# First-group start-up: loading and statistics of the first group in place, prologue scratch moved to other buffers, edge-halo copies taken from the halo buffer

A Trainium2 kernel in raw Bass, reviewed for correctness before it was run.

## The reference

~~~python
import numpy as np
import jax
import jax.numpy as jnp
def _softmax(x, axis=-1):
    return jax.nn.softmax(x, axis=axis)
def _gelu(x):
    return jax.nn.gelu(x, approximate=True)
def _silu(x):
    return jax.nn.silu(x)
def _sigmoid(x):
    return jax.nn.sigmoid(x)
def _layernorm(x, axis=-1, eps=1e-5):
    m = jnp.mean(x, axis=axis, keepdims=True)
    v = jnp.var(x, axis=axis, keepdims=True)
    return (x - m) / jnp.sqrt(v + eps)
def _scatter_add(tgt, idx, src, axis=0):
    return tgt.at[idx].add(src)
def _segment_sum(src, seg, n):
    return jax.ops.segment_sum(src, seg, n)
kernel_name = 'mk_conv_preact_d2_conv_nchw16_cb7268'
def setup_inputs(seed: int = 0):
    np.random.seed(seed)
    _w = jnp.asarray
    def _rec_inputs():
        import jax
        import jax.numpy as jnp
        _gk = jax.random.key(seed)
        x = -0.0001546 + 1 * jax.random.normal(jax.random.fold_in(_gk, 1), (1, 16, 2048, 2048), jnp.float32)
        return x
    x = _rec_inputs()
    def _L0_conv_setup():
        import jax, jax.numpy as jnp
        import numpy as np
        N, C, H, W = (2, 16, 2048, 2048)
        R, S = (6, 11)
        PAD_H, PAD_W = (5, 5)
        key = jax.random.key(seed)
        k1, k2 = jax.random.split(key)
        x = jax.random.normal(k1, (N, C, H, W), dtype=jnp.float32)
        weight = jax.random.normal(k2, (C, R, S), dtype=jnp.float32) * 0.1
        return {'x': x, 'weight': weight}
    _L0_conv_all = _L0_conv_setup()
    _L0_conv_in = {k: v for k, v in _L0_conv_all.items() if k in ('weight', )}
    del _L0_conv_all
    def _L1_conv_setup():
        import jax, jax.numpy as jnp
        import numpy as np
        key = jax.random.key(seed)
        ks = jax.random.split(key, 7)
        B, H, N = (2, 16, 2048)
        DIM = 64
        qk_dots = jax.random.normal(ks[0], (B, H, N, N), dtype=jnp.float32)
        W1 = jax.random.normal(ks[1], (1, DIM), dtype=jnp.float32) / 1.0
        b1 = jnp.zeros((DIM,), dtype=jnp.float32)
        W2 = jax.random.normal(ks[2], (DIM, DIM), dtype=jnp.float32) / np.sqrt(DIM)
        b2 = jnp.zeros((DIM,), dtype=jnp.float32)
        W3 = jax.random.normal(ks[3], (DIM, H), dtype=jnp.float32) / np.sqrt(DIM)
        b3 = jnp.zeros((H,), dtype=jnp.float32)
        return {'qk_dots': qk_dots, 'W1': W1, 'b1': b1, 'W2': W2, 'b2': b2, 'W3': W3, 'b3': b3}
    _L1_conv_all = _L1_conv_setup()
    _L1_conv_in = {k: v for k, v in _L1_conv_all.items() if k in ('W1', 'b1', 'W2', 'b2', 'W3', 'b3', )}
    del _L1_conv_all
    return {
        "x": x,
        "L0_conv_weight": _L0_conv_in["weight"],
        "L1_conv_W1": _L1_conv_in["W1"],
        "L1_conv_b1": _L1_conv_in["b1"],
        "L1_conv_W2": _L1_conv_in["W2"],
        "L1_conv_b2": _L1_conv_in["b2"],
        "L1_conv_W3": _L1_conv_in["W3"],
        "L1_conv_b3": _L1_conv_in["b3"],
    }
def reference(x, L0_conv_weight, L1_conv_W1, L1_conv_b1, L1_conv_W2, L1_conv_b2, L1_conv_W3, L1_conv_b3):
    import jax
    import jax.numpy as jnp
    def _L0_conv_ref(x, weight):
        import jax, jax.numpy as jnp
        import numpy as np
        N, C, H, W = (2, 16, 2048, 2048)
        R, S = (6, 11)
        PAD_H, PAD_W = (5, 5)
        causal_mask = jnp.tril(jnp.ones((H, W), dtype=bool))
        xm = jnp.where(causal_mask, x, jnp.zeros((), x.dtype))
        y = jax.lax.conv_general_dilated(xm, weight[:, None, :, :], window_strides=(1, 1), padding=((PAD_H, R - 1 - PAD_H), (PAD_W, S - 1 - PAD_W)), dimension_numbers=('NCHW', 'OIHW', 'NCHW'), feature_group_count=C)
        return jnp.where(causal_mask, y, jnp.zeros((), y.dtype))
    def _L1_conv_ref(qk_dots, W1, b1, W2, b2, W3, b3):
        import jax, jax.numpy as jnp
        import numpy as np
        n = qk_dots.shape[-1]
        dtype = qk_dots.dtype
        pos = jnp.arange(-n + 1, n, dtype=dtype)[:, None]
        h = jax.nn.relu(pos @ W1 + b1)
        h = jax.nn.relu(h @ W2 + b2)
        table = h @ W3 + b3
        idx = jnp.arange(n)[:, None] - jnp.arange(n)[None, :] + (n - 1)
        bias = table[idx]
        bias = jnp.transpose(bias, (2, 0, 1))
        return qk_dots + bias
    def _gn(v, G=8, eps=1e-5):
        B_, C_, H_, W_ = v.shape
        g = v.reshape(B_, G, C_ // G, H_, W_)
        m = jnp.mean(g, axis=(2, 3, 4), keepdims=True)
        s = jnp.var(g, axis=(2, 3, 4), keepdims=True)
        return ((g - m) / jnp.sqrt(s + eps)).reshape(v.shape)
    def _ln_c(v, eps=1e-6):
        m = jnp.mean(v, axis=1, keepdims=True)
        s = jnp.var(v, axis=1, keepdims=True)
        return (v - m) / jnp.sqrt(s + eps)
    def _ln_t(v, eps=1e-5):
        m = jnp.mean(v, axis=-1, keepdims=True)
        s = jnp.var(v, axis=-1, keepdims=True)
        return (v - m) / jnp.sqrt(s + eps)
    def _to_tokens(v):
        B_, C_, H_, W_ = v.shape
        return v.reshape(B_, C_, H_ * W_).transpose(0, 2, 1)
    def _from_tokens(t, like):
        B_, C_, H_, W_ = like.shape
        return t.transpose(0, 2, 1).reshape(B_, C_, H_, W_)
    x = x + _L0_conv_ref(_gn(x), L0_conv_weight)
    x = x + _L1_conv_ref(_gn(x), L1_conv_W1, L1_conv_b1, L1_conv_W2, L1_conv_b2, L1_conv_W3, L1_conv_b3)
    return x
_drawn_inputs = setup_inputs
def setup_inputs(seed=0):
    import zlib
    import numpy as np
    out = dict(_drawn_inputs(seed))
    spreads = {'L1_conv_b1': (0.0, 2.0), 'L1_conv_b2': (0.0, 2.0), 'L1_conv_b3': (0.0, 2.0)}
    factors = {'x': 8.0, 'L0_conv_weight': 38.509}
    for name, (base, spread) in spreads.items():
        noise = np.random.default_rng([zlib.crc32(name.encode()), seed]).standard_normal(out[name].shape)
        drawn = base * np.exp(spread * noise) if base else spread * noise
        out[name] = jnp.asarray(drawn.astype(out[name].dtype))
    for name, factor in factors.items():
        out[name] = (out[name] * factor).astype(out[name].dtype)
    return out
~~~

## The kernel before

This version passed the check below.

Parts that the change does not touch are left out, as marked.

~~~python
import concourse.bass as bass
from concourse import mybir
from contextlib import ExitStack
def preact_conv_kernel(nc, x, wflip, w1, b1, w2, b2, w3, b3, out):
    f32, f16, bf16 = mybir.dt.float32, mybir.dt.float16, mybir.dt.bfloat16
    ALU = mybir.AluOpType
    ACT = mybir.ActivationFunctionType
    AX = mybir.AxisListType
    _, CH, HH, WW = x.shape
    _, TR, TS = wflip.shape
    DIM = w2.shape[0]
    P, K, BW = 128, 4, 512
    CPG = 2
    G = CH // CPG
    NBAND = HH // (P * K)
    XC = P // K
    NPC = 4
    TIN = NPC * XC
    PADC = TS // 2
    TOUT = TIN - PADC
    STEP = TIN - 2 * PADC
    WC = XC + TS - 1
    NE = TR + K - 1
    ROWN = CPG * HH * WW
    EPS = 1e-5
    WSCALE = 256.0
    NB3 = 3
    AHEAD = 4
    def band_tiles(b):
        return -(-(BW * (b + 1) - TOUT) // STEP) + 1
    TILES = [(c, b, t) for c in range(CPG) for b in range(NBAND) for t in range(band_tiles(b))]
    NT = len(TILES)
    NTC = NT // CPG
    MAXT = band_tiles(NBAND - 1)
    is_diag = [STEP * t + TIN > BW * b for c, b, t in TILES]
    DIAG_BEFORE = [sum(is_diag[:n]) for n in range(NT + 1)]
    ND = DIAG_BEFORE[NT]
    EDGES = [(n, BW * (b + 1) - STEP * (t + 1)) for n, (c, b, t) in enumerate(TILES)
# ... lines 39 to 41 left out
    NEDGE = len(EDGES)
    LOWER = [(c, b, q) for c in range(CPG) for b in range(NBAND) for q in range(b + 1)]
    NL = len(LOWER)
    first_tile = {blk: next(n for n, (c, b, t) in enumerate(TILES)
                            if (c, b) == blk[:2] and STEP * t + TIN > BW * blk[2]) for blk in LOWER}
    last_tile = {blk: next(n for n, (c, b, t) in enumerate(TILES)
                           if (c, b) == blk[:2] and STEP * t + TOUT >= BW * (blk[2] + 1)) for blk in LOWER}
    def units_of(c, b, q0, q1):
        odd = (q1 - q0) % 2
        return ([(c, b, q0, 1, r, 2) for r in (0, 2)] if odd else []) + [
            (c, b, q, 2, r, 1) for q in range(q0 + odd, q1, 2) for r in range(K)]
    KEPT = [u for c in range(CPG) for u in [(c, 2, 0, 1, 0, 4), (c, 2, 1, 2, 0, 2), (c, 2, 1, 2, 2, 2),
                                            (c, 3, 0, 2, 0, 2), (c, 3, 0, 2, 2, 2), (c, 3, 2, 2, 0, 2), (c, 3, 2, 2, 2, 2)]]
    STREAM = [u for c in range(CPG) for b in range(NBAND)
              for u in (units_of(c, b, 0, b + 1) if b < 2 else []) + units_of(c, b, b + 1, NBAND)]
    NU = len(STREAM)
    NR = 2 * len(KEPT)
    first_use = lambda u: first_tile[u[:3]]
    A_EARLY = [(0, b, q, 1, r, 2) for b in range(2) for q in range(b + 1) for r in (0, 2)]
    A_STREAM = [u for c in range(CPG) for b in range(NBAND)
                for u in units_of(c, b, b + 1 if c == 0 and b < 2 else 0, NBAND)]
    NA = len(A_STREAM)
    N_ENTRIES = CPG * NBAND * NBAND * K
    NAB, NUB = 4, 4
    UPPER_PER_CH = NBAND * (NBAND - 1) // 2
    LO_ENTRIES = CPG * (NBAND * NBAND - UPPER_PER_CH) * K
    BIAS_LOAD, BIAS_SHIFT = {1: 43}, {1: 46}
    U_WINDOW = ((3, 41), (47, 87))
    A_LO, A_END = -16, 73
    U_WEIGHT = lambda n: 1.8 if n < 10 else 1.5 if n > 82 else 1.0
    U_ON_DVE = lambda n, u: n > 85 or (u % 2 == 1 if n > 78 or 36 < n < 42 else u % 4 == 3)
    NEXT_BIAS_LOAD = 89
    TRANSIT_LOAD = {1: {(0, 0): 24, (1, 0): 31, (1, 1): 37}, 0: {(0, 0): 54, (1, 0): 59, (1, 1): 63}}
    EARLY_STATS = (60, 62, 65, 67, 70, 72)
    W_LOAD, W_BUILD = {1: 10, 0: 55}, {1: 20, 0: 65}
# ... lines 77 to 79 left out
    FINISH_LO = STATS2 + 1
# ... lines 81 to 83 left out
    PIECES = []
# ... lines 85 to 94 left out
    NPIECE = len(PIECES)
    piece_end = {i: max(j for j, x in enumerate(PIECES) if x[1] == i) + 1 for i in range(NL)}
    spill_pos = {i: last_tile[LOWER[i]] + 2 for i in range(NL) if LOWER[i][1] < 2}
    def reload_pos(blk, h):
        return max(kept_pos[blk][h] + 3, min(kept_pos[blk][h] + 5, first_use(blk) - AHEAD - 4))
    KEPT_LEAD = 15
    kept_pos = {}
    for c in range(CPG):
        at = (FINISH_LO, BIAS_SHIFT[1] + 1)[c]
        for blk in KEPT:
            if blk[0] == c:
                at = max(at, first_use(blk) - KEPT_LEAD)
                hurry = first_use(blk) - AHEAD - at < 7
                kept_pos[blk] = (at, at if hurry else at + 1)
                at = kept_pos[blk][1] + 1
    def a_items(positions, s, n, do_a, do_next):
        at_start = isinstance(s, int) and s == 0 and n == 0
        now = [(s, a) for a, at in enumerate(positions) if at == n or (at_start and at < 0)]
        return (now if do_a else []) + [(s + 1, a) for a, at in enumerate(positions) if do_next and at == n - NT]
    def plan(do_a, do_b, do_c, on_dve=None):
        traffic = [0.0] * (NT + 8)
        lap = do_a and do_b and do_c
        def book(at, megabytes, over=2):
            for i in range(over):
                traffic[at + i] += megabytes / over
        for blk in KEPT:
            if do_c:
# ... lines 122 to 130 left out
        book(NEXT_BIAS_LOAD, 1.8 * do_b)
        def spread(count, megabytes, lo, hi, weight):
            around = lambda n: [traffic[i % NT] + (traffic[NT + i] if lap and 0 <= i < 8 else 0.0)
                                for i in range(n - 1, n + 2)]
# ... lines 135 to 169 left out
    STEADY = plan(True, True, True)
    on_dve = STEADY.on_dve
    u_before = [[sum(v == d for v in on_dve[:u]) for u in range(NU + 1)] for d in (False, True)]
    N_DVE, N_POOL = u_before[1][NU], u_before[0][NU]
    xv = x.rearrange("o c (b p k) w -> (o c) b p k w", p=P, k=K)
    ov = out.rearrange("o c (b p k) w -> (o c) b p k w", p=P, k=K)
    taps_dram = nc.dram_tensor("taps_scratch", [CH * TR, XC * WC], f32, kind="Internal").ap()
    taps_v = taps_dram.rearrange("(c r) (p j) -> c p r j", r=TR, j=WC)
    NPOS = 2 * HH
    bias_dram = nc.dram_tensor("bias_scratch", [CH, NPOS], f32, kind="Internal").ap()
    VLO = -(WW - 1)
    NV = BW * (NBAND - 1) + K - 1 - VLO + 1
    ctx = ExitStack()
    with ctx:
        def sb(name, shape, dt):
            return ctx.enter_context(nc.sbuf_tensor(name, shape, dt))
        def sem(name):
            return ctx.enter_context(nc.semaphore(name))
# ... lines 188 to 196 left out
        XT = sb("XT", [P, NB3, 2, NPC, P + 2], f16)
# ... lines 198 to 200 left out
        MLO = -STEP * (band_tiles(0) - 1) - (TIN - 1)
        MW = 728
# ... lines 203 to 209 left out
        wback = sb("wback", [P, CPG], f32)
        def col(t, i):
            return t[:, i:i + 1]
        wsc = sb("wsc", [P, CH, 2], f32)
# ... lines 214 to 218 left out
        w2s = sb("w2s", [DIM, DIM], f32)
        w3s = sb("w3s", [DIM, CH], f32)
        psT = [ctx.enter_context(nc.psum_tensor(f"psT{i}", [P, NPC, P], f32)) for i in range(NB3)]
        psY = [ctx.enter_context(nc.psum_tensor(f"psY{i}", [P, K, TIN], f32)) for i in range(NB3)]
        total = ctx.enter_context(nc.psum_tensor("total", [P, BW], f32))
        ones = sb("ones", [P, P], f32)
        junk = ctx.enter_context(nc.psum_tensor("junk", [P, BW], f32))
        def flat(t):
            return t[:, :, :].rearrange("p a b -> p (a b)")
        pos_in = flat(kept[(0, 3)])[0:DIM, 0:NPOS]
        h1 = flat(kept[(0, 3)])[0:DIM, NPOS:2 * NPOS]
        h2 = flat(kept[(1, 3)])[0:DIM, 0:NPOS]
        table = flat(kept[(1, 3)])[0:CH, NPOS:2 * NPOS]
        zeros = flat(kept[(0, 2)])[0:CH * TR, 0:XC * WC]
        wall = flat(kept[(1, 2)])[:, 0:CH * TR * TS]
        const_ready = sem("const_ready")
        small_loaded = sem("small_loaded")
        wall_loaded = sem("wall_loaded")
        zeros_ready = sem("zeros_ready")
        taps_zeroed = sem("taps_zeroed")
        taps_stored = sem("taps_stored")
        pos_ready = sem("pos_ready")
        h1_ready = sem("h1_ready")
        mlp2_done = sem("mlp2_done")
# ... lines 243 to 293 left out
        gn2_ready = sem("gn2_ready")
        def chan(g, c):
            return CPG * g + c
        def wait(eng, s, value):
            if not isinstance(value, int) or value > 0:
                eng.wait_ge(s, value)
        def wait_alone(eng, s, value):
            if not isinstance(value, int) or value > 0:
                eng.wait_ge(s, value)
                eng.nop(nofuse=True)
        def part(t, u, r=0, rows=None):
            c, b, q, nq, r0, nr = u
            return t[:, r0 + r:r0 + (r + rows if rows else nr), BW * q:BW * (q + nq)]
        def unit_of(t, i, u):
            return t[:, i, :, :].rearrange("p h w -> p (h w)").rearrange("p (r w) -> p r w", r=u[5])
        BIAS_KEPT = 1 - BW - VLO
# ... lines 310 to 322 left out
            stage(0, True, False, False, True)
            stage(1, True, True, False, True)
            for s in range(2, G - 1):
                stage(s, True, True, True, True)
            stage(G - 1, True, True, True, False)
            stage(G, False, True, True, False)
            stage(G + 1, False, False, True, False)
        @block.sync
        def _(sp):
            sp.dma_start(small[:, 0:1], w1.rearrange("o d -> d o")).then_inc(small_loaded, 16)
            sp.dma_start(small[:, 1:2], b1.rearrange("(d o) -> d o", o=1)).then_inc(small_loaded, 16)
            sp.dma_start(small[:, 2:3], b2.rearrange("(d o) -> d o", o=1)).then_inc(small_loaded, 16)
            sp.dma_start(small[0:CH, 3:4], b3.rearrange("(d o) -> d o", o=1)).then_inc(small_loaded, 16)
            sp.dma_start(w2s[:, :], w2).then_inc(small_loaded, 16)
            sp.dma_start(w3s[:, :], w3).then_inc(small_loaded, 16)
            wf = wflip.rearrange("c r s -> (c r s)")
            sp.dma_start(wall, wf.partition_broadcast(P)).then_inc(wall_loaded, 16)
            sp.wait_ge(zeros_ready, 1)
            sp.dma_start(taps_dram[:, :], zeros).then_inc(taps_zeroed, 16)
            sp.wait_ge(taps_zeroed, 16)
            sp.dma_start(bass.AP(taps_dram.tensor, 0, [[XC * WC, CH * TR], [WC + 1, XC], [1, TS]]),
                         bass.AP(wflip.tensor, 0, [[TS, CH * TR], [0, XC], [1, TS]])).then_inc(taps_stored, 16)
            def stage(s, do_a, do_b, do_c, do_next):
                p, ga, gb, gc = plan(do_a, do_b, do_c, on_dve), s, s - 1, s - 2
                if isinstance(s, int) and s == 1:
                    sp.wait_ge(table_ready, 8)
                    sp.dma_start(bias_dram[:, :], table).then_inc(table_stored, 16)
                    sp.wait_ge(table_stored, 16)
                    sp.wait_ge(scale_chain, 6)
                for n in range(NT):
                    for g, a in a_items(p.a_load, s, n, do_a, do_next):
                        u = A_STREAM[a]
                        wait_alone(sp, a_done, g * NA + (a - NAB + 1 if a >= NAB else 0))
                        sp.dma_start(unit_of(abuf, a % NAB, u), part(xv[chan(g, u[0]), u[1]], u)
                                     ).then_inc(a_loaded[a % NAB], 16)
                    if do_b:
                        load_transit(gb, 1, n)
                        if n == W_LOAD[1]:
                            load_taps(gb, 1)
                    if do_a and n == W_LOAD[0]:
                        load_taps(ga, 0)
                    if do_a:
                        load_transit(ga, 0, n)
                    if do_c:
                        for u in range(NU):
                            if p.u_load[u] == n:
                                c, b, q, nq = STREAM[u][:4]
                                wait_alone(sp, u_stored[u % NUB], 16 * (gc * (NU // NUB) + u // NUB))
                                spilled = q <= b
                                if spilled:
                                    for i in range(nq):
                                        wait_alone(sp, x1_spilled[(b, q + i)], 16 * (chan(gc, c) + 1))
                                src = (ov if spilled else xv)[chan(gc, c), b]
                                sp.dma_start(unit_of(ubuf, u % NUB, STREAM[u]), part(src, STREAM[u])
                                             ).then_inc(u_loaded[u % NUB], 16)
                        if n == BIAS_LOAD[1]:
                            load_bias(gc, 1)
                    if do_b:
                        for blk in KEPT:
                            for h in range(2):
                                if reload_pos(blk, h) == n:
                                    load_kept(gb, blk, h)
                        if n == NEXT_BIAS_LOAD:
                            load_bias(gb, 0)
            def load_kept(g, blk, h):
                c, b = blk[:2]
                half = blk[5] // 2
                wait_alone(sp, kept_stored[(blk, h)], 16 * g)
                sp.dma_start(part(kept[(c, b)], blk, half * h, half), part(xv[chan(g, c), b], blk, half * h, half)
                             ).then_inc(kept_loaded[blk], 16)
            def load_transit(g, c, n):
                for (b, q), at in TRANSIT_LOAD[c].items():
                    if at == n:
                        wait_alone(sp, x1_spilled[(b, q)], 16 * chan(g, c))
                        i = LOWER.index((1 - c, b, q))
                        wait_alone(sp, pieces_done, NPIECE * (g - 1 + c) + piece_end[i] if c or not isinstance(g, int) or g else 0)
                        sp.dma_start(transit[b][:, :, BW * q:BW * (q + 1)],
                                     xv[chan(g, c), b][:, :, BW * q:BW * (q + 1)]
                                     ).then_inc(x_loaded[(c, b, q)], 16)
            def load_taps(g, c):
                sp.wait_ge(taps_stored, 16)
                wait_alone(sp, w_built, chan(g, c))
                if isinstance(g, int) and g == 0 and c == 0:
                    sp.wait_ge(const_ready, 7)
# ... lines 407 to 409 left out
            def load_bias(g, c):
                wait_alone(sp, kept_done, g * NR + c * (NR // 2))
                for done, of in ((u_added, u_before[0]), (u_finished, u_before[1])):
                    wait_alone(sp, done, g * of[NU] + c * of[NU // 2])
                row = bias_dram[bass.ds(chan(g, c), 1), :]
                src = bass.AP(row.tensor, row.offset, [[K, P], [1, NV]])
                sp.dma_start(bias[:, :], src).then_inc(bias_loaded, 16)
            stages(stage)
        @block.scalar
        def _(act):
            act.wait_ge(small_loaded, 96)
            act.wait_ge(pos_ready, 1)
            act.wait_ge(const_ready, 7)
            nc.scalar.activation(h1, pos_in, ACT.Relu, bias=small[:, 1:2], scale=small[:, 0:1]).then_inc(h1_ready, 1)
            for j in range(NPOS // BW):
                cols = slice(j * BW, (j + 1) * BW)
                act.wait_ge(mlp2_done, j + 1)
                nc.scalar.activation(h2[:, cols], psT[j % 2][0:DIM, :, :].rearrange("p a b -> p (a b)"),
                                     ACT.Relu, bias=small[:, 2:3]).then_inc(h2_ready, 1)
                act.wait_ge(mlp3_done, j + 1)
                nc.scalar.activation(table[:, cols], psY[j % 2][0:CH, :, :].rearrange("p a b -> p (a b)"),
                                     ACT.Identity, bias=small[0:CH, 3:4]).then_inc(table_ready, 1)
            def norm(g, n):
                c, b, t = TILES[n]
                N = NT * g + n
                for q in range(b + 1):
                    if first_tile[(c, b, q)] == n:
                        if b < 2:
                            act.wait_ge(x_loaded[(c, b, q)], 16 * (chan(g, c) + 1))
                        for blk in KEPT:
                            if blk[:3] == (c, b, q):
                                act.wait_ge(kept_loaded[blk], 32 * (g + 1))
                wait(act, transposed, N - NB3 + 1)
                if n > 0 and is_diag[n - 1] and not is_diag[n]:
# ... lines 444 to 450 left out
                if rest:
                    last = nc.scalar.activation(to[:, :, whole, 0:rest], slot(c, b)[:, :, x0 + XC * whole:x0 + width],
                                                ACT.Identity, bias=col(normp, 1), scale=col(normp, 0))
                last.then_inc(diag_normed if is_diag[n] else xn_ready, 1)
            def split_hi(g, n):
                N = NT * g + n
                act.wait_ge(transposed, N + 1)
                wait(act, convolved, N - NB3 + 1)
                wait(act, halo_out, N - NB3 + 1)
                for e, _ in EDGES:
                    if n == e + NB3:
                        act.wait_ge(edge_copied, 16 * K * (NEDGE * g + edges_before(n)))
                nc.scalar.copy(XT[:, n % NB3, 0, :, 2:P + 2], psT[n % NB3][:, :, :]).then_inc(hi_ready, 1)
            def copy_edge(g, n, w):
                c, b, t = TILES[n]
                act.wait_ge(lo_ready, NT * g + n + 1)
                act.wait_ge(halo_zeroed, chan(g, c) + 1)
                piece_i, col = divmod(STEP, XC)
                for k in range(K):
                    act.dma_start(halo[XC * k:XC * k + w, t + 1, :, 0, :],
                                  XT[XC * k + col:XC * k + col + w, n % NB3, :, piece_i, P:P + 2]
                                  ).then_inc(edge_copied, 16)
            def piece(g, j):
                _, i, r, nr, c0, c1, done = PIECES[j]
                c, b, q = LOWER[i]
                act.wait_ge(evicted, NT * g + done + 1)
                if j == 0:
                    act.wait_ge(cur_ready, 2 * g + 2)
                    wait(act, squares_read, g)
                wait(act, pieces_done, NPIECE * g + j)
                nc.scalar.activation(junk[:, 0:nr * (c1 - c0)].rearrange("p (r c) -> p r c", r=nr),
                                     slot(c, b)[:, r:r + nr, BW * q + c0:BW * q + c1], ACT.Square,
                                     bias=col(cur, 3), accum_out=squares[:, j:j + 1]).then_inc(pieces_done, 1)
            def spill(g, i):
                c, b, q = LOWER[i]
# ... lines 486 to 495 left out
            def shift_bias(g, c, columns):
                act.wait_ge(bias_loaded, 16 * (chan(g, c) + 1))
                nc.scalar.activation(bias[:, 0:columns], bias[:, 0:columns], ACT.Identity, bias=col(outp, 1)
                                     ).then_inc(bias_shifted, 1)
# ... lines 500 to 504 left out
            def store_stream(g, u):
                c, b = STREAM[u][:2]
                of = u_before[on_dve[u]]
                act.wait_ge(u_finished if on_dve[u] else u_added, of[NU] * g + of[u] + 1)
                act.dma_start(part(ov[chan(g, c), b], STREAM[u]), unit_of(ubuf, u % NUB, STREAM[u])
                              ).then_inc(u_stored[u % NUB], 16)
            def stage(s, do_a, do_b, do_c, do_next):
                p, ga, gb, gc = plan(do_a, do_b, do_c, on_dve), s, s - 1, s - 2
                for n in range(NT):
# ... lines 514 to 522 left out
                    if n + AHEAD < NT:
                        if do_b:
                            norm(gb, n + AHEAD)
                    elif do_a:
                        if n + AHEAD == NT:
                            act.wait_ge(gn1_ready, 2 * ga + 2)
                        norm(ga, n + AHEAD - NT)
                    if do_b:
                        for e, w in EDGES:
                            if e == n:
                                copy_edge(gb, e, w)
                        for j in range(NPIECE):
                            if PIECES[j][0] == n:
                                piece(gb, j)
                        for i, at in spill_pos.items():
                            if at == n:
                                spill(gb, i)
                    if do_a and n == ROOT1:
                        act.wait_ge(s1_root, s * 2 + 1)
# ... lines 542 to 565 left out
            for s in x1_spilled.values():
                act.wait_ge(s, 16 * CH)
        @block.vector
        def _(dve):
            nc.vector.memset(zeros, 0.0).then_inc(zeros_ready, 1)
            dve.wait_ge(wall_loaded, 16)
            wv = wall.rearrange("p (c i) -> p c i", c=CH)
            hiw, low = squares[:, 0:CH], squares[:, CH:2 * CH]
            nc.vector.tensor_reduce(out=hiw, in_=wv, axis=AX.X, op=ALU.max).then_inc(scale_chain, 1)
            nc.vector.tensor_reduce(out=low, in_=wv, axis=AX.X, op=ALU.min).then_inc(scale_chain, 1)
            dve.wait_ge(scale_chain, 2)
            nc.vector.scalar_tensor_tensor(out=hiw, in0=low, scalar=-1.0, in1=hiw, op0=ALU.mult,
                                           op1=ALU.max).then_inc(scale_chain, 1)
            dve.wait_ge(scale_chain, 3)
            nc.vector.tensor_scalar(low, hiw, 1e-30, None, ALU.max).then_inc(scale_chain, 1)
            dve.wait_ge(scale_chain, 4)
            nc.vector.tensor_scalar(wsc[:, :, 1], low, 1.0 / WSCALE, None, ALU.mult).then_inc(scale_chain, 1)
            dve.wait_ge(scale_chain, 5)
            nc.vector.reciprocal(wsc[:, :, 0], wsc[:, :, 1]).then_inc(scale_chain, 1)
            def split_lo(g, n):
                N = NT * g + n
                dve.wait_ge(hi_ready, N + 1)
                nc.vector.tensor_tensor(XT[:, n % NB3, 1, :, 2:P + 2], psT[n % NB3][:, :, :],
                                        XT[:, n % NB3, 0, :, 2:P + 2], ALU.subtract).then_inc(lo_ready, 1)
            def evict(g, n):
                c, b, t = TILES[n]
                N = NT * g + n
# ... lines 593 to 596 left out
                if n % NTC == 0:
                    dve.wait_ge(wback_ready, chan(g, c) + 1)
                if is_diag[n]:
                    nc.vector.tensor_tensor(y, y, mask_at(b, t, c0, c1), ALU.mult).then_inc(conv_masked, 1)
                    dve.wait_ge(conv_masked, ND * g + DIAG_BEFORE[n] + 1)
                nc.vector.scalar_tensor_tensor(out=xs, in0=y, scalar=col(wback, c), in1=xs,
                                               op0=ALU.mult, op1=ALU.add, accum_out=sums[:, n:n + 1]
                                               ).then_inc(evicted, 1)
            def take_stats(u, row):
                c, b, q0, nq, r0, nr = u
                for q, r in [(q, r) for q in range(nq) for r in range(nr)]:
                    if q0 + q <= b:
                        e = ((c * (NBAND * (NBAND + 1) // 2) + b * (b + 1) // 2 + q0 + q) * K) + r0 + r
                    else:
                        up = sum(NBAND - 1 - bb for bb in range(b)) + q0 + q - b - 1
                        e = LO_ENTRIES + (c * UPPER_PER_CH + up) * K + r0 + r
                    last = nc.vector.bn_stats(entries[:, e, :], row(q, r))
                return last
            def stream_stats(g, a):
                uses = (NA - a % NAB + NAB - 1) // NAB
                if a == 0:
                    wait(dve, s1_chain, 11 * g - 8)
                dve.wait_ge(a_loaded[a % NAB], 16 * (g * uses + a // NAB + 1))
                take_stats(A_STREAM[a], lambda q, r: abuf[:, a % NAB, q + r, :]).then_inc(a_done, 1)
            def early_stats(g, i):
                c, b, q0, nq, r0, nr = A_EARLY[i]
                if r0 == 0:
                    dve.wait_ge(x_loaded[(c, b, q0)], 16 * (chan(g, c) + 1))
                take_stats(A_EARLY[i], lambda q, r: transit[b][:, r0 + r, BW * (q0 + q):BW * (q0 + q + 1)]
                           ).then_inc(early_done, 1)
            def inv_root(v, t, chain, base, root, g):
                dve.wait_ge(root, 2 * g + 2)
                nc.vector.reciprocal(t[:, 7:8], t[:, 6:7]).then_inc(chain, 1)
                dve.wait_ge(chain, base + 1)
                nc.vector.scalar_tensor_tensor(out=t[:, 8:9], in0=t[:, 7:8], scalar=t[:, 5:6], in1=t[:, 6:7],
                                               op0=ALU.mult, op1=ALU.add).then_inc(chain, 1)
                dve.wait_ge(chain, base + 2)
                nc.vector.tensor_scalar(t[:, 8:9], t[:, 8:9], 0.5, None, ALU.mult).then_inc(chain, 1)
                dve.wait_ge(chain, base + 3)
                nc.vector.reciprocal(t[:, 9:10], t[:, 8:9]).then_inc(chain, 1)
                dve.wait_ge(chain, base + 4)
            L1 = 11
            def stats1(g, part):
                base = g * L1
                if part == 0:
                    dve.wait_ge(a_done, NA * (g + 1))
                    dve.wait_ge(early_done, len(A_EARLY) * (g + 1))
                    nc.vector.memset(t1[:, 14:15], 0.0).then_inc(s1_chain, 1)
                    flat_e = entries[:, :, :].rearrange("p e s -> p (e s)")
                    nc.vector.bn_aggr(t1[:, 0:2], flat_e).then_inc(s1_chain, 1)
                    nc.vector.bn_aggr(nxt[:, 1:3], flat_e[:, LO_ENTRIES * 6:]).then_inc(s1_chain, 1)
                elif part == 1:
                    dve.wait_ge(s1_summed, 2 * g + 1)
                    nc.vector.tensor_scalar(col(nxt, 0), total[:, 0:1], 1.0 / P, None, ALU.mult).then_inc(s1_chain, 1)
                    dve.wait_ge(s1_chain, base + 4)
                    nc.vector.tensor_tensor(t1[:, 10:11], t1[:, 0:1], col(nxt, 0), ALU.subtract
# ... lines 653 to 660 left out
                else:
# ... lines 662 to 664 left out
                    dve.wait_ge(s1_chain, base + 11)
            def hand_over_norm(ga, gb):
                if gb is not None:
                    dve.wait_ge(diag_normed, ND * (gb + 1))
                nc.vector.tensor_copy(normp[:, 0:1], t1[:, 9:10]).then_inc(gn1_ready, 1)
                nc.vector.tensor_copy(normp[:, 1:2], t1[:, 11:12]).then_inc(gn1_ready, 1)
            def hand_over_sums(g):
                nc.vector.tensor_copy(cur[:, 0:3], nxt[:, :]).then_inc(cur_ready, 1)
                nc.vector.tensor_scalar(col(cur, 3), col(nxt, 0), -1.0, None, ALU.mult).then_inc(cur_ready, 1)
            NUP = float(CPG * UPPER_PER_CH * K * BW)
            L2 = 13
            def sum_tiles(g):
                dve.wait_ge(evicted, NT * (g + 1))
                nc.vector.tensor_reduce(out=t2[:, 0:1], in_=sums[:, :], axis=AX.X, op=ALU.add).then_inc(tiles_summed, 1)
            def stats2(g, part):
                base = g * L2
                def link(i, ins):
# ... lines 682 to 714 left out
            def build_weights(g, c):
# ... lines 716 to 721 left out
                nc.vector.tensor_scalar(wsplit[:, c, 0, :, :], wstage[:, :, :], sc, None, ALU.mult
                                        ).then_inc(w_hi_built, 1)
                dve.wait_ge(w_hi_built, chan(g, c) + 1)
                nc.vector.scalar_tensor_tensor(out=wsplit[:, c, 1, :, :], in0=wstage[:, :, :], scalar=sc,
                                               in1=wsplit[:, c, 0, :, :], op0=ALU.mult, op1=ALU.subtract
                                               ).then_inc(w_built, 1)
            def finish_kept(g, blk, h):
                c, b, q, nq, r0, nr = blk
                if h == 0:
                    if c == 0:
                        dve.wait_ge(bias_kept_shifted, g + 1)
                    else:
                        dve.wait_ge(bias_shifted, chan(g, c) + 1)
                v = part(kept[(c, b)], blk, nr // 2 * h, nr // 2)
                nc.vector.scalar_tensor_tensor(out=v, in0=v, scalar=col(outp, 0), in1=bias_at(blk, nr // 2 * h, nr // 2),
                                               op0=ALU.mult, op1=ALU.add).then_inc(kept_done, 1)
            def finish_stream(g, u):
                dve.wait_ge(bias_shifted, chan(g, STREAM[u][0]) + 1)
                dve.wait_ge(bias_kept_shifted, g + 1)
                dve.wait_ge(u_loaded[u % NUB], 16 * (g * (NU // NUB) + u // NUB + 1))
# ... lines 742 to 744 left out
            def stage(s, do_a, do_b, do_c, do_next):
                p, ga, gb, gc = plan(do_a, do_b, do_c, on_dve), s, s - 1, s - 2
                for n in range(NT):
# ... lines 748 to 768 left out
                            for h in range(2):
                                if kept_pos[blk][h] == n:
                                    finish_kept(gc, blk, h)
                        for u in range(NU):
                            if p.u[u] == n and on_dve[u]:
                                finish_stream(gc, u)
                    for g, a in a_items(p.a, s, n, do_a, do_next):
                        stream_stats(g, a)
                    if do_a:
                        if n in EARLY_STATS:
                            early_stats(ga, EARLY_STATS.index(n))
                        for part, at in enumerate(STATS1):
                            if at == n:
                                stats1(ga, part)
                        if n == W_BUILD[0]:
                            build_weights(ga, 0)
                        if n == HAND_OVER_NORM:
                            hand_over_norm(ga, gb if do_b else None)
                    if do_b and n == W_BUILD[1]:
                        build_weights(gb, 1)
            stages(stage)
        @block.gpsimd
        def _(pool):
            nc.gpsimd.iota(pos_in, pattern=[[1, NPOS]], base=-(HH - 1), channel_multiplier=0,
# ... lines 793 to 797 left out
            nc.gpsimd.memset(ones[:, :], 1.0).then_inc(const_ready, 1)
            pool.wait_ge(const_ready, 5)
            nc.gpsimd.affine_select(out=mask[:, :], in_=mask[:, :], pattern=[[1, MW]], compare_op=ALU.is_ge,
                                    fill=0.0, base=MLO, channel_multiplier=K).then_inc(const_ready, 1)
            nc.gpsimd.affine_select(out=ident[:, :], in_=ident[:, :], pattern=[[-1, P]], compare_op=ALU.not_equal,
                                    fill=1.0, base=0, channel_multiplier=1).then_inc(const_ready, 1)
            pool.wait_ge(const_ready, 7)
            def mask_tile(g, n):
                c, b, t = TILES[n]
                pool.wait_ge(diag_normed, ND * g + DIAG_BEFORE[n] + 1)
                v = xn[:, n % NB3, :, :, :]
                m = mask_at(b, t, 0, TIN)
                m = bass.AP(m.tensor, m.offset, [m.ap[0], [-XC, NPC], [1, K], [-1, XC]])
                nc.gpsimd.tensor_tensor(v, v, m, ALU.mult).then_inc(xn_ready, 1)
            def halo_from(g, n):
                c, b, t = TILES[n]
                N = NT * g + n
                if n % NTC == 0:
                    wait_alone(pool, halo_out, N)
                    nc.gpsimd.memset(halo[:, :, :, :, :], 0.0).then_inc(halo_zeroed, 1)
                    wait_alone(pool, halo_zeroed, chan(g, c) + 1)
                wait_alone(pool, convolved, N - NB3 + 1)
                for e, _ in EDGES:
                    if n > e and (c, t) == (TILES[e][0], TILES[e][2] + 1):
                        wait_alone(pool, edge_copied, 16 * K * (NEDGE * g + edges_before(n)))
                nc.gpsimd.tensor_copy(XT[:, n % NB3, :, :, 0:2], halo[:, t, :, :, :]).then_inc(halo_in, 1)
            def halo_to(g, n):
                c, b, t = TILES[n]
                N = NT * g + n
                wait_alone(pool, halo_in, N + 1)
                wait_alone(pool, lo_ready, N + 1)
                nc.gpsimd.tensor_copy(halo[:, t, :, :, :], XT[:, n % NB3, :, :, P:P + 2]).then_inc(halo_out, 1)
            def add_bias(g, u):
                c = STREAM[u][0]
                if u_before[0][u] == u_before[0][c * (NU // CPG)]:
                    wait_alone(pool, bias_shifted, chan(g, c) + 1)
                    wait_alone(pool, bias_kept_shifted, g + 1)
                pool.wait_ge(u_scaled, N_POOL * g + u_before[0][u] + 1)
                v = unit_of(ubuf, u % NUB, STREAM[u])
                nc.gpsimd.tensor_tensor(v, v, bias_at(STREAM[u]), ALU.add).then_inc(u_added, 1)
            def stage(s, do_a, do_b, do_c, do_next):
                p, ga, gb, gc = plan(do_a, do_b, do_c, on_dve), s, s - 1, s - 2
                for n in range(NT):
# ... lines 841 to 861 left out
        def _(pe):
            pe.wait_ge(small_loaded, 96)
            pe.wait_ge(h1_ready, 1)
            for j in range(NPOS // BW):
# ... lines 866 to 871 left out
                if j >= 2:
                    pe.wait_ge(table_ready, j - 1)
                nc.tensor.matmul(psY[j % 2][0:CH, :, :].rearrange("p a b -> p (a b)"), w3s[:, :], h2[:, cols],
                                 start=True, stop=True).then_inc(mlp3_done, 1)
            pe.wait_ge(table_ready, 8)
            pe.wait_ge(const_ready, 7)
            def transpose(N, m):
                wait(pe, lo_ready, N - NB3 + 1)
                pe.wait_ge(xn_ready, N + 1)
                for i in range(NPC):
                    last = nc.tensor.transpose(psT[m][:, i, :], xn[:, m, i, :, :].rearrange("p k c -> p (k c)"), ident[:, :])
                last.then_inc(transposed, 1)
            def convolve(N, m, c):
                pe.wait_ge(lo_ready, N + 1)
                pe.wait_ge(halo_in, N + 1)
                wait(pe, evicted, N - NB3 + 1)
# ... lines 888 to 944 left out
_INS = ["x", "w", "w1", "b1", "w2", "b2", "w3", "b3"]
def kernel(x, L0_conv_weight, L1_conv_W1, L1_conv_b1, L1_conv_W2, L1_conv_b2, L1_conv_W3, L1_conv_b3):
# ... lines 947 to 954 left out
    for name, v in zip(_INS, values):
        a = _np.ascontiguousarray(v)
        arrays[f"in_{name}"] = a
        args.append(nc.dram_tensor(f"in_{name}", a.shape, _mybir.dt.from_np(a.dtype), kind="ExternalInput").ap())
    out = nc.dram_tensor("out_0", x.shape, _mybir.dt.float32, kind="ExternalOutput").ap()
# ... lines 960 to 963 left out
~~~

## The change

The first group should start without a long prologue. Most of its lower blocks go straight into their resident `transit` and `kept` tiles and their statistics are taken there, so only 30 units instead of 58 stream through `abuf`. The position-bias MLP, the zeros and the weight broadcast move to `ubuf`, `bias` and half of one kept tile, and the small loads move to the scalar queue so they overlap the first x loads. The edge-halo DMA now reads the halo row already saved by GpSimd, which frees `XT` sooner.

~~~diff
--- before.py
+++ after.py
@@ -60,8 +60,23 @@
     A_EARLY = [(0, b, q, 1, r, 2) for b in range(2) for q in range(b + 1) for r in (0, 2)]
     A_STREAM = [u for c in range(CPG) for b in range(NBAND)
                 for u in units_of(c, b, b + 1 if c == 0 and b < 2 else 0, NBAND)]
     NA = len(A_STREAM)
+    A_FIRST = [u for c in range(CPG) for b in range(NBAND)
+               for u in units_of(c, b, b + 1 if c == 0 or b >= 2 else 0, NBAND)]
+    NA0 = len(A_FIRST)
+    IN_PLACE = len(A_EARLY) + len(KEPT)
+    FIRST_LOADS = [("transit", (b, q)) for b in range(2) for q in range(b + 1)]
+    for i, u in enumerate(KEPT):
+        FIRST_LOADS += [("kept", u)] + [("stream", a) for a in range(NA0 * i // len(KEPT), NA0 * (i + 1) // len(KEPT))]
+    TAPS_AT, W_LOAD_AT, W_BUILD_AT = 8, 24, 40
+    def a_base(g):
+        return 0 if g == 0 else NA0 + NA * (g - 1)
+    def a_loads(g, a):
+        of = lambda count: -(-(count - a % NAB) // NAB)
+        return a // NAB + 1 + (of(NA0) + of(NA) * (g - 1) if g else 0)
+    def early_total(g):
+        return IN_PLACE + len(A_EARLY) * g
     N_ENTRIES = CPG * NBAND * NBAND * K
     NAB, NUB = 4, 4
     UPPER_PER_CH = NBAND * (NBAND - 1) // 2
     LO_ENTRIES = CPG * (NBAND * NBAND - UPPER_PER_CH) * K
@@ -107,10 +122,11 @@
                 hurry = first_use(blk) - AHEAD - at < 7
                 kept_pos[blk] = (at, at if hurry else at + 1)
                 at = kept_pos[blk][1] + 1
     def a_items(positions, s, n, do_a, do_next):
-        at_start = isinstance(s, int) and s == 0 and n == 0
-        now = [(s, a) for a, at in enumerate(positions) if at == n or (at_start and at < 0)]
+        if s == 0:
+            return [(1, a) for a, at in enumerate(positions) if n == NT - 1 and at < 0]
+        now = [(s, a) for a, at in enumerate(positions) if at == n]
         return (now if do_a else []) + [(s + 1, a) for a, at in enumerate(positions) if do_next and at == n - NT]
     def plan(do_a, do_b, do_c, on_dve=None):
         traffic = [0.0] * (NT + 8)
         lap = do_a and do_b and do_c
@@ -224,14 +240,14 @@
         ones = sb("ones", [P, P], f32)
         junk = ctx.enter_context(nc.psum_tensor("junk", [P, BW], f32))
         def flat(t):
             return t[:, :, :].rearrange("p a b -> p (a b)")
-        pos_in = flat(kept[(0, 3)])[0:DIM, 0:NPOS]
-        h1 = flat(kept[(0, 3)])[0:DIM, NPOS:2 * NPOS]
-        h2 = flat(kept[(1, 3)])[0:DIM, 0:NPOS]
-        table = flat(kept[(1, 3)])[0:CH, NPOS:2 * NPOS]
-        zeros = flat(kept[(0, 2)])[0:CH * TR, 0:XC * WC]
-        wall = flat(kept[(1, 2)])[:, 0:CH * TR * TS]
+        pos_in = ubuf[0:DIM, :, :, :].rearrange("p a b c -> p (a b c)")
+        h1 = flat(kept[(1, 3)])[0:DIM, NPOS:2 * NPOS]
+        h2 = pos_in
+        table = h1[0:CH, :]
+        zeros = bias[0:CH * TR, 0:XC * WC]
+        wall = bias[:, XC * WC:XC * WC + CH * TR * TS]
         const_ready = sem("const_ready")
         small_loaded = sem("small_loaded")
         wall_loaded = sem("wall_loaded")
         zeros_ready = sem("zeros_ready")
@@ -328,41 +344,53 @@
             stage(G, False, True, True, False)
             stage(G + 1, False, False, True, False)
         @block.sync
         def _(sp):
-            sp.dma_start(small[:, 0:1], w1.rearrange("o d -> d o")).then_inc(small_loaded, 16)
-            sp.dma_start(small[:, 1:2], b1.rearrange("(d o) -> d o", o=1)).then_inc(small_loaded, 16)
-            sp.dma_start(small[:, 2:3], b2.rearrange("(d o) -> d o", o=1)).then_inc(small_loaded, 16)
-            sp.dma_start(small[0:CH, 3:4], b3.rearrange("(d o) -> d o", o=1)).then_inc(small_loaded, 16)
-            sp.dma_start(w2s[:, :], w2).then_inc(small_loaded, 16)
-            sp.dma_start(w3s[:, :], w3).then_inc(small_loaded, 16)
-            wf = wflip.rearrange("c r s -> (c r s)")
-            sp.dma_start(wall, wf.partition_broadcast(P)).then_inc(wall_loaded, 16)
-            sp.wait_ge(zeros_ready, 1)
-            sp.dma_start(taps_dram[:, :], zeros).then_inc(taps_zeroed, 16)
-            sp.wait_ge(taps_zeroed, 16)
-            sp.dma_start(bass.AP(taps_dram.tensor, 0, [[XC * WC, CH * TR], [WC + 1, XC], [1, TS]]),
-                         bass.AP(wflip.tensor, 0, [[TS, CH * TR], [0, XC], [1, TS]])).then_inc(taps_stored, 16)
+            def load_first():
+                for i, (kind, of) in enumerate(FIRST_LOADS):
+                    if kind == "transit":
+                        b, q = of
+                        sp.dma_start(transit[b][:, :, BW * q:BW * (q + 1)], xv[0, b][:, :, BW * q:BW * (q + 1)]
+                                     ).then_inc(x_loaded[(0, b, q)], 16)
+                    elif kind == "stream":
+                        wait_alone(sp, a_done, max(0, of - NAB + 1))
+                        sp.dma_start(unit_of(abuf, of % NAB, A_FIRST[of]), part(xv[A_FIRST[of][0], A_FIRST[of][1]], A_FIRST[of])
+                                     ).then_inc(a_loaded[of % NAB], 16)
+                    else:
+                        if of == KEPT[-2]:
+                            sp.wait_ge(table_ready, 8)
+                            sp.dma_start(bias_dram[:, :], table).then_inc(table_stored, 16)
+                            sp.wait_ge(table_stored, 16)
+                        for h in range(2):
+                            load_kept(0, of, h)
+                    if i == 2:
+                        sp.wait_ge(zeros_ready, 1)
+                        sp.dma_start(taps_dram[:, :], zeros).then_inc(taps_zeroed, 16)
+                    if i == TAPS_AT:
+                        sp.wait_ge(taps_zeroed, 16)
+                        sp.dma_start(bass.AP(taps_dram.tensor, 0, [[XC * WC, CH * TR], [WC + 1, XC], [1, TS]]),
+                                     bass.AP(wflip.tensor, 0, [[TS, CH * TR], [0, XC], [1, TS]])).then_inc(taps_stored, 16)
+                    if i == W_LOAD_AT:
+                        load_taps(0, 0)
             def stage(s, do_a, do_b, do_c, do_next):
                 p, ga, gb, gc = plan(do_a, do_b, do_c, on_dve), s, s - 1, s - 2
-                if isinstance(s, int) and s == 1:
-                    sp.wait_ge(table_ready, 8)
-                    sp.dma_start(bias_dram[:, :], table).then_inc(table_stored, 16)
-                    sp.wait_ge(table_stored, 16)
+                if s == 0:
+                    load_first()
+                if s == 1:
                     sp.wait_ge(scale_chain, 6)
                 for n in range(NT):
                     for g, a in a_items(p.a_load, s, n, do_a, do_next):
                         u = A_STREAM[a]
-                        wait_alone(sp, a_done, g * NA + (a - NAB + 1 if a >= NAB else 0))
+                        wait_alone(sp, a_done, a_base(g) + (a - NAB + 1 if a >= NAB else 0))
                         sp.dma_start(unit_of(abuf, a % NAB, u), part(xv[chan(g, u[0]), u[1]], u)
                                      ).then_inc(a_loaded[a % NAB], 16)
                     if do_b:
                         load_transit(gb, 1, n)
                         if n == W_LOAD[1]:
                             load_taps(gb, 1)
-                    if do_a and n == W_LOAD[0]:
-                        load_taps(ga, 0)
-                    if do_a:
+                    if do_a and s > 0:
+                        if n == W_LOAD[0]:
+                            load_taps(ga, 0)
                         load_transit(ga, 0, n)
                     if do_c:
                         for u in range(NU):
                             if p.u_load[u] == n:
@@ -379,9 +407,9 @@
                             load_bias(gc, 1)
                     if do_b:
                         for blk in KEPT:
                             for h in range(2):
-                                if reload_pos(blk, h) == n:
+                                if reload_pos(blk, h) == n and gb > 0:
                                     load_kept(gb, blk, h)
                         if n == NEXT_BIAS_LOAD:
                             load_bias(gb, 0)
             def load_kept(g, blk, h):
@@ -416,8 +444,15 @@
                 sp.dma_start(bias[:, :], src).then_inc(bias_loaded, 16)
             stages(stage)
         @block.scalar
         def _(act):
+            act.dma_start(wall, wflip.rearrange("c r s -> (c r s)").partition_broadcast(P)).then_inc(wall_loaded, 16)
+            act.dma_start(small[:, 0:1], w1.rearrange("o d -> d o")).then_inc(small_loaded, 16)
+            act.dma_start(small[:, 1:2], b1.rearrange("(d o) -> d o", o=1)).then_inc(small_loaded, 16)
+            act.dma_start(small[:, 2:3], b2.rearrange("(d o) -> d o", o=1)).then_inc(small_loaded, 16)
+            act.dma_start(small[0:CH, 3:4], b3.rearrange("(d o) -> d o", o=1)).then_inc(small_loaded, 16)
+            act.dma_start(w2s[:, :], w2).then_inc(small_loaded, 16)
+            act.dma_start(w3s[:, :], w3).then_inc(small_loaded, 16)
             act.wait_ge(small_loaded, 96)
             act.wait_ge(pos_ready, 1)
             act.wait_ge(const_ready, 7)
             nc.scalar.activation(h1, pos_in, ACT.Relu, bias=small[:, 1:2], scale=small[:, 0:1]).then_inc(h1_ready, 1)
@@ -456,21 +491,16 @@
                 N = NT * g + n
                 act.wait_ge(transposed, N + 1)
                 wait(act, convolved, N - NB3 + 1)
                 wait(act, halo_out, N - NB3 + 1)
-                for e, _ in EDGES:
-                    if n == e + NB3:
-                        act.wait_ge(edge_copied, 16 * K * (NEDGE * g + edges_before(n)))
                 nc.scalar.copy(XT[:, n % NB3, 0, :, 2:P + 2], psT[n % NB3][:, :, :]).then_inc(hi_ready, 1)
             def copy_edge(g, n, w):
                 c, b, t = TILES[n]
-                act.wait_ge(lo_ready, NT * g + n + 1)
-                act.wait_ge(halo_zeroed, chan(g, c) + 1)
+                act.wait_ge(halo_out, NT * g + n + 1)
                 piece_i, col = divmod(STEP, XC)
                 for k in range(K):
                     act.dma_start(halo[XC * k:XC * k + w, t + 1, :, 0, :],
-                                  XT[XC * k + col:XC * k + col + w, n % NB3, :, piece_i, P:P + 2]
-                                  ).then_inc(edge_copied, 16)
+                                  halo[XC * k + col:XC * k + col + w, t, :, piece_i, :]).then_inc(edge_copied, 16)
             def piece(g, j):
                 _, i, r, nr, c0, c1, done = PIECES[j]
                 c, b, q = LOWER[i]
                 act.wait_ge(evicted, NT * g + done + 1)
@@ -528,9 +558,9 @@
                             act.wait_ge(gn1_ready, 2 * ga + 2)
                         norm(ga, n + AHEAD - NT)
                     if do_b:
                         for e, w in EDGES:
-                            if e == n:
+                            if e + 1 == n:
                                 copy_edge(gb, e, w)
                         for j in range(NPIECE):
                             if PIECES[j][0] == n:
                                 piece(gb, j)
@@ -612,19 +642,32 @@
                         e = LO_ENTRIES + (c * UPPER_PER_CH + up) * K + r0 + r
                     last = nc.vector.bn_stats(entries[:, e, :], row(q, r))
                 return last
             def stream_stats(g, a):
-                uses = (NA - a % NAB + NAB - 1) // NAB
                 if a == 0:
                     wait(dve, s1_chain, 11 * g - 8)
-                dve.wait_ge(a_loaded[a % NAB], 16 * (g * uses + a // NAB + 1))
-                take_stats(A_STREAM[a], lambda q, r: abuf[:, a % NAB, q + r, :]).then_inc(a_done, 1)
+                dve.wait_ge(a_loaded[a % NAB], 16 * a_loads(g, a))
+                take_stats((A_STREAM if g else A_FIRST)[a], lambda q, r: abuf[:, a % NAB, q + r, :]).then_inc(a_done, 1)
             def early_stats(g, i):
                 c, b, q0, nq, r0, nr = A_EARLY[i]
                 if r0 == 0:
                     dve.wait_ge(x_loaded[(c, b, q0)], 16 * (chan(g, c) + 1))
                 take_stats(A_EARLY[i], lambda q, r: transit[b][:, r0 + r, BW * (q0 + q):BW * (q0 + q + 1)]
                            ).then_inc(early_done, 1)
+            def first_stats():
+                for i, (kind, of) in enumerate(FIRST_LOADS):
+                    if kind == "transit":
+                        for j, u in enumerate(A_EARLY):
+                            if u[1:3] == of:
+                                early_stats(0, j)
+                    elif kind == "stream":
+                        stream_stats(0, of)
+                    else:
+                        dve.wait_ge(kept_loaded[of], 32)
+                        take_stats(of, lambda q, r: part(kept[of[:2]], of)[:, r, BW * q:BW * (q + 1)]
+                                   ).then_inc(early_done, 1)
+                    if i == W_BUILD_AT:
+                        build_weights(0, 0)
             def inv_root(v, t, chain, base, root, g):
                 dve.wait_ge(root, 2 * g + 2)
                 nc.vector.reciprocal(t[:, 7:8], t[:, 6:7]).then_inc(chain, 1)
                 dve.wait_ge(chain, base + 1)
@@ -638,10 +681,10 @@
             L1 = 11
             def stats1(g, part):
                 base = g * L1
                 if part == 0:
-                    dve.wait_ge(a_done, NA * (g + 1))
-                    dve.wait_ge(early_done, len(A_EARLY) * (g + 1))
+                    dve.wait_ge(a_done, a_base(g + 1))
+                    dve.wait_ge(early_done, early_total(g))
                     nc.vector.memset(t1[:, 14:15], 0.0).then_inc(s1_chain, 1)
                     flat_e = entries[:, :, :].rearrange("p e s -> p (e s)")
                     nc.vector.bn_aggr(t1[:, 0:2], flat_e).then_inc(s1_chain, 1)
                     nc.vector.bn_aggr(nxt[:, 1:3], flat_e[:, LO_ENTRIES * 6:]).then_inc(s1_chain, 1)
@@ -774,14 +817,16 @@
                                 finish_stream(gc, u)
                     for g, a in a_items(p.a, s, n, do_a, do_next):
                         stream_stats(g, a)
                     if do_a:
-                        if n in EARLY_STATS:
+                        if n == 0 and s == 0:
+                            first_stats()
+                        if n in EARLY_STATS and s > 0:
                             early_stats(ga, EARLY_STATS.index(n))
                         for part, at in enumerate(STATS1):
                             if at == n:
                                 stats1(ga, part)
-                        if n == W_BUILD[0]:
+                        if n == W_BUILD[0] and s > 0:
                             build_weights(ga, 0)
                         if n == HAND_OVER_NORM:
                             hand_over_norm(ga, gb if do_b else None)
                     if do_b and n == W_BUILD[1]:
@@ -825,8 +870,11 @@
                 c, b, t = TILES[n]
                 N = NT * g + n
                 wait_alone(pool, halo_in, N + 1)
                 wait_alone(pool, lo_ready, N + 1)
+                for e, _ in EDGES:
+                    if n > e and (c, t) == (TILES[e][0], TILES[e][2]):
+                        wait_alone(pool, edge_copied, 16 * K * (NEDGE * g + edges_before(n)))
                 nc.gpsimd.tensor_copy(halo[:, t, :, :, :], XT[:, n % NB3, :, :, P:P + 2]).then_inc(halo_out, 1)
             def add_bias(g, u):
                 c = STREAM[u][0]
                 if u_before[0][u] == u_before[0][c * (NU // CPG)]:
~~~

## The check

The check is the build for the chip, then a run in the instruction-level simulator with its race detector on. The run must end, and the outputs must be finite and agree with the reference within bounds. The ways it can end:

A. it passes
B. a data race: two accesses to the same memory (SBUF, PSUM or DRAM) that nothing orders, a PSUM bank conflict among them
C. a semaphore race: a wait that different increments can meet, or an increment or clear that is not ordered with a wait and can change what the wait sees
D. deadlock or hang: instructions wait on each other for ever, whether the build finds the cycle, the simulator stops, or the run times out
E. NaN or inf turns up in an output or on the way
F. wrong values: finite, but they differ from the reference by more than the check allows
G. a read of memory that was never written or still holds another tile's data, or an access out of bounds
H. the build refuses the kernel: no space, an operand or instruction that the hardware rules do not allow, or a check of the builder such as low-precision accumulation
I. the chip stops the program with an error

## The review, before the run

**Least trusted: scratch in `kept[(1, 3)]` against the early kept loads.**

`h1 = flat(kept[(1, 3)])[0:DIM, NPOS:2 * NPOS]` and `table = h1[0:CH, :]`. NPOS is 4096. `part` and `flat` imply a [128, 4, 2048] tile, so the scratch is exactly rows 2 and 3 at all columns.

The four units of this tile, in KEPT order, are:
- KEPT[10] = (1,3,0,2,0,2): rows 0-1, columns 0-1023.
- KEPT[11] = (1,3,0,2,2,2): rows 2-3, columns 0-1023.
- KEPT[12] = (1,3,2,2,0,2): rows 0-1, columns 1024-2047.
- KEPT[13] = (1,3,2,2,2,2): rows 2-3, columns 1024-2047.

The guard is `if of == KEPT[-2]`, which is KEPT[12]. Only there does SP wait for `table_ready` 8 and store the table. KEPT[11] comes first: it sits at FIRST_LOADS index 3 + 11 + 23 = 37, and KEPT[12] at 3 + 12 + 25 = 40. So two DMAs write flat columns 4096-5119 and 6144-7167, which are table chunks 0, 1, 4 and 5, before any MLP wait.

Nothing else orders them:
- `load_kept(0, …)` waits for `kept_stored` at 0, which is no wait.
- Earlier SP waits are `a_done` (up to 19), `zeros_ready`, `taps_zeroed`, `taps_stored` and `const_ready` 7. None depends on `h1_ready`, `mlp3_done` or `table_ready`.
- DVE's progress up to there depends on loads and `wall_loaded` only.

The DMA writes are therefore unordered with ACT's writes of h1 and table and with PE's reads of h1. SP's later read `sp.dma_start(bias_dram[:, :], table)` is also unordered with them: it follows on the same queue with no wait on `kept_loaded`. The Trainium skill's DMA page says one queue does not order a dependent DMA; only the completion semaphore does.

Should timing favour the MLP, x overwrites half the table before it is stored. If not, ACT overwrites x. Values are wrong either way, but the race detector should report first.

**Other scratch.**
- `pos_in`/`h2` in `ubuf`: 4·2·512 = 4096 columns fit. ACT writes h2 after `mlp2_done`, after h1 has read pos_in. The first `u_load` is in stage 2, after SP has passed `table_ready` 8. Safe.
- table over h1: chunk j is written after `mlp3_done` j+1, later than the PE read of h1 chunk j. Safe.
- `zeros` and `wall` in `bias`: columns 0-1343 and 1344-2399 of 3587. Before the first `load_bias`, SP has waited for `taps_zeroed` and, at `s == 1`, `scale_chain` 6. Safe.

**Counts.**
- Statistics cover 6·2 + 14·4 + 30·2 = 128 entries = N_ENTRIES.
- `early_done`: 6 + 14 = 20, then 6 per group, matching `early_total`.
- `a_done`: 30, then 58 per group, matching `a_base(g + 1)`.
- `a_loads`: slot totals 8, 8, 7, 7 for the first group, then 15, 15, 14, 14. They sum to 30 and 58.
- `a_items` at `s == 0` moves all negative positions to n = 89. The stage-1 items are the same set as before.
- `kept_loaded` reaches 32 for group 0, and `gb > 0` prevents a second load.

**Deadlock.** SP and DVE walk FIRST_LOADS in one order, and stream loads lead by at most four slots. `load_taps` at 24 precedes `build_weights` at 40. The small loads ride ACT's own queue, so `table_ready` does not depend on blocked SP work. No cycle found.

**Halo.** `copy_edge` waits for `halo_out` of tile e. `halo_from` waits for `edge_copied` before reading row t+1, and the new wait in `halo_to` protects row t until the DMA has read it. `XT` is no longer a DMA source, so dropping the wait in `split_hi` is sound.

**Numerics and shapes.** The bn_stats inputs are the same 512-wide rows and the indices are in range.

Chances: A 4%, B 84%, C 2%, D 2%, E 1%, F 5%, G 1%, H 1%, I 0%.
Forecast: B.

## The result

The version failed with a data race.

~~~text
RaceCondition: Single-core race (core 0)
WRITE(kept_c1_band3) without proper synchronization with prior op READ(kept_c1_band3) which is PE instruction #1, but this WRITE is only synchronized with PE instructions through #0. The current op is SDMA packets on HWDGE queue of SP (qSPDynamicHW) engines 0,1,2,3,4,5,6,7,8,9,10,11,12,13,14,15 (#54 on engine 0).
Prior Instruction I-25376 :  PE Matmult wait:S[h1_ready]>=1 out=[dt.float32@psT0_set:[[512, 64], [1, 512]]] in=[dt.float32@kept_c1_band3_set+4096:[[8192, 64], [1, 512]], dt.float32@w2s_set:[[64, 64], [1, 64]]] start_tensor_calc=True stop_tensor_calc=True tile_size=(64, 64) tile_position=(0, 0)  update:S[mlp2_done]++1
Current Instruction I-148 :  SP DMACopy out=[dt.float32@kept_c1_band3_set+4096:[[8192, 128], [1, 1024]]] in=[dt.float32@in_x_set+7344128:[[8192, 128], [1, 1024]]] queue=qSPDynamicHW mode=Copy oob_is_err=True cce_op=AluOpType.bypass single_packet=False ant_dge_precooked=True  update:S[kept_loaded_130222]+=16
~~~

## The repair

A later version passed the same check. Against the failing version:

~~~diff
--- before.py
+++ after.py
@@ -350,19 +350,19 @@
                     if kind == "transit":
                         b, q = of
                         sp.dma_start(transit[b][:, :, BW * q:BW * (q + 1)], xv[0, b][:, :, BW * q:BW * (q + 1)]
                                      ).then_inc(x_loaded[(0, b, q)], 16)
                     elif kind == "stream":
                         wait_alone(sp, a_done, max(0, of - NAB + 1))
                         sp.dma_start(unit_of(abuf, of % NAB, A_FIRST[of]), part(xv[A_FIRST[of][0], A_FIRST[of][1]], A_FIRST[of])
                                      ).then_inc(a_loaded[of % NAB], 16)
                     else:
-                        if of == KEPT[-2]:
+                        if of == KEPT[-3]:
                             sp.wait_ge(table_ready, 8)
                             sp.dma_start(bias_dram[:, :], table).then_inc(table_stored, 16)
                             sp.wait_ge(table_stored, 16)
                         for h in range(2):
                             load_kept(0, of, h)
                     if i == 2:
                         sp.wait_ge(zeros_ready, 1)
                         sp.dma_start(taps_dram[:, :], zeros).then_inc(taps_zeroed, 16)
                     if i == TAPS_AT:
~~~

## Why

**The fault.** The change moves the MLP scratch so that `h1 = flat(kept[(1, 3)])[0:DIM, NPOS:2 * NPOS]` and `table = h1[0:CH, :]`. NPOS is 4096 and a row of the tile holds 2048 columns, so the scratch is rows 2 and 3 of `kept[(1, 3)]`. The change also makes the sync engine fill that tile with x during the first group, in `load_first`. The guard that should keep the two apart is `if of == KEPT[-2]`.

KEPT has 14 units. KEPT[-2] is KEPT[12] = (1, 3, 2, 2, 0, 2), which covers rows 0 and 1 and so never touches the scratch. The first unit that does is KEPT[11] = (1, 3, 0, 2, 2, 2), rows 2 and 3, columns 0 to 1023. It comes one kept unit earlier: index 37 in FIRST_LOADS against 40. So its two DMAs are issued before `sp.wait_ge(table_ready, 8)`.

**The message.** `load_kept(0, KEPT[11], 0)` has `half` = 1 and writes one row at offset 2 · 2048 = 4096, 1024 columns wide. That is the reported `kept_c1_band3_set+4096:[[8192, 128], [1, 1024]]`. The source offset agrees: channel 1 gives 4194304, band 3 gives 3 · 512 · 2048 = 3145728 and row 2 gives 4096, together 7344128, the `in_x_set+7344128` of the message. The prior access is a PE read of 512 columns at the same offset with `w2s`. It updates `mlp2_done`, so it is the second-layer matmul on chunk 0 of `h1`.

No earlier wait of the sync engine leads back to that matmul. `kept_stored` is waited for at 16 · 0, which is skipped. The `a_done` waits (up to 19) rest on loads and DVE work. `zeros_ready`, `taps_zeroed`, `taps_stored` and `const_ready` come from elsewhere in the prologue. `table_ready`, which would give the order, is waited for too late.

**The repair.** One line changes, to `if of == KEPT[-3]`, which is KEPT[11]. The wait for `table_ready` 8, the store of `table` and the wait for `table_stored` 16 now stand before the loads of both units that touch rows 2 and 3, KEPT[11] and KEPT[13].

`table_ready` 8 means ACT has written all eight table chunks. Before it writes a chunk, ACT also waits for `mlp2_done` of that chunk, which the matmul that reads that chunk of `h1` raises. So every read of `h1` is over. `table_stored` 16 means the table has left SBUF. This is a cure, because the missing order is put in; the check is not avoided. KEPT[10] stays ahead of the wait and may, since it lies in rows 0 and 1.

The store of `table` had the same weakness in the failing version. It was issued behind the KEPT[11] loads with no wait on `kept_loaded`. The same line removes this.

The rest of the change has nothing to do with the fault and passes unchanged in the later version: the scratch in `ubuf` and `bias`, the counts in `a_base`, `a_loads` and `early_total`, the small loads on the scalar queue and the halo copies from `halo`.

**Not settled.** The message lists the PE read of chunk 0 as prior and the DMA write as current. The run stopped there, so it does not show in which order the conflicting accesses would fall on a chip, or what the outputs would have been. Nor does it show why the detector reported the PE read before any conflict with ACT's accesses.

## On a chip

Yes, it can do harm on a chip: by the code, x rows can land in `h1` or `table` while PE or ACT still uses them or before the table is stored, or ACT can write over x that has just arrived. The architecture overview in the Trainium skill says engines run in parallel and that unsynchronised access to the same memory is a real hazard. Which of these orders the timing would give is not run.

## The review in hindsight

The review forecast the race and named its place. The deciding step was to write out the four KEPT units of `kept[(1, 3)]` as rows and columns and to set them beside the scratch in rows 2 and 3. That showed that the guarded unit, KEPT[12], lies outside the scratch and that KEPT[11], the first one inside, comes at index 37 with the wait only at 40. It then listed the waits of the sync engine up to that point and found none that leads to the MLP. The message bears out the tile, the write and the PE reads of `h1`.

One sentence goes further than its proof: "Values are wrong either way". It weighs two clean orders, the MLP before the loads or after them, and does not work through overlaps in between, such as the store of `table`, which nothing orders after the loads, reading it before x lands. The forecast does not depend on it, since the missing order alone makes the race.

## What to carry to other kernels

When scratch is laid inside a tile that is later loaded in pieces, write out each piece as rows and columns and find the first one that overlaps the scratch. The guard must stand before that piece, not merely before some piece of the tile. When a change moves loads ahead of a prologue, check afresh that the issuing engine has waited for the last readers and writers of the scratch, because an issue point late in the list gives no order.
